# A change to a kernel

A Trainium2 kernel in Tile for eight cores. Each change is traced through the code before it is run; then its result is given, and at the end why.

## The inputs

From the reference program:

~~~python
kernel_name = 'mk_pixart_seq_d1_seqx_r4_af85eb'
~~~

The reference program's inputs, by name, type and shape, before any split over the cores:

~~~text
x: bfloat16 [4, 512, 256]
cond_1024: bfloat16 [4, 256]
ctx_1024: bfloat16 [4, 1601, 256]
L0_xcond_w_ada: bfloat16 [256, 2304]
L0_xcond_b_ada: bfloat16 [2304]
L0_xcond_w_qkv: bfloat16 [256, 768]
L0_xcond_b_qkv: bfloat16 [768]
L0_xcond_w_so: bfloat16 [256, 256]
L0_xcond_b_so: bfloat16 [256]
L0_xcond_w_q: bfloat16 [256, 256]
L0_xcond_b_q: bfloat16 [256]
L0_xcond_w_kv: bfloat16 [256, 512]
L0_xcond_b_kv: bfloat16 [512]
L0_xcond_w_co: bfloat16 [256, 256]
L0_xcond_b_co: bfloat16 [256]
L0_xcond_w_m1: bfloat16 [256, 2048]
L0_xcond_b_m1: bfloat16 [2048]
L0_xcond_w_m2: bfloat16 [1024, 256]
L0_xcond_b_m2: bfloat16 [256]
~~~

## The kernel

This version passes the check below. Parts that the changes do not touch are left out, as marked.

~~~python
from concourse import bass, mybir
from concourse.masks import make_identity
A = mybir.AluOpType
AF = mybir.ActivationFunctionType
ET = mybir.EngineType
F = mybir.dt.float32
B = mybir.dt.bfloat16
H = mybir.dt.float16
X = mybir.AxisListType.X
C = 256
HID = 1024
LC = 1601
NKT = 13
EPS = 1e-6
CSZ = [100] * 15 + [101]
SPL = [(0, 400), (400, 400), (800, 400), (1200, 401)]
MSC = 256.0
def input_shard_spec():
    bb = ("core_a", "core_b")
    return {
        "x": (bb, None, None),
        "cond_1024": (bb, None),
        "ctx_1024": (bb, None, None),
    }
def kernel(tc, ins, outs):
# ... lines 26 to 30 left out
    W = {k[len("L0_xcond_"):]: v for k, v in ins.items() if k.startswith("L0_xcond_")}
    with tc.sbuf_pool(name="const", bufs=1) as cp, \
# ... lines 33 to 36 left out
        def sbank(dt=F, n=512):
            return psS.tile([128, n if dt == F else 2 * n], dt, name="sb_", tag="S")
# ... lines 39 to 42 left out
        xt = cp.tile([128, 2, C], B, name="xt")
        condc = cp.tile([128, 2], B, name="condc")
        wada = cp.tile([128, 2, 9 * C], B, name="wada")
        wada_v = W["w_ada"][:, :].rearrange("(k p) n -> p k n", p=128)
        brow = cp.tile([96, 128], B, name="brow")
        nc.gpsimd.memset(brow[:], 0.0)
        rows = {}
        def brl(eng, key, ap, r0, n):
            eng.dma_start(out=brow[r0:r0 + n, :], in_=ap.rearrange("(r p) -> r p", p=128))
            rows[key] = r0
        def wload(name, eng, kk):
            n = W[name].shape[1]
            t = cp.tile([128, kk, n], B, name=name)
            eng.dma_start(out=t[:], in_=W[name][:, :].rearrange("(k p) n -> p k n", p=128))
            return t
        rv = lambda ap: ap.rearrange("(o n) -> o n", o=1)
        rowv = cp.tile([1, 9 * C], B, name="rowv")
        with nc.allow_non_contiguous_dma(reason="small"):
            nc.scalar.dma_start(out=condc[:], in_=cond[0, :].rearrange("(k p) -> p k", p=128))
        nc.scalar.dma_start(out=wada[:, :, 0:2 * C], in_=wada_v[:, :, 0:2 * C])
        wqkv = wload("w_qkv", nc.scalar, 2)
        nc.sync.dma_start(out=xt[64:128, :, :], in_=x[0, bass.ds(64 + 256 * h, 192), :].rearrange("(i p) c -> p i c", p=64)[:, 0:3:2, :])
        nc.sync.dma_start(out=xt[0:64, 0, :], in_=x[0, bass.ds(128 + 256 * h, 64), :])
        nc.sync.dma_start(out=xt[0:64, 1, :], in_=x[0, bass.ds(256 - 256 * h, 64), :])
        nc.sync.dma_start(out=rowv[0:1, 7 * C:9 * C], in_=rv(W["b_qkv"][0:512]))
        ctxs = cp.tile([128, NKT, C], B, name="ctxs")
        nc.sync.dma_start(out=ctxs[:, 0:12, :], in_=ctx[0, 0:1536, :].rearrange("(t p) c -> p t c", p=128))
        nc.sync.dma_start(out=ctxs[0:65, 12, :], in_=ctx[0, 1536:1601, :])
        brl(nc.gpsimd, "ada", W["b_ada"][:], 0, 18)
        brl(nc.gpsimd, "sv", W["b_qkv"][512:768], 32, 2)
        with nc.allow_non_contiguous_dma(reason="small"):
            nc.gpsimd.dma_start(out=brow[34:38, :].rearrange("a (j e) -> a j e", e=32)[:, :, 0:16],
                                in_=W["b_kv"][0:256].rearrange("(a j d) -> a j d", j=4, d=16))
        rows["ck"] = 34
        wkv = wload("w_kv", nc.sync, 2)
        nc.sync.dma_start(out=wada[:, :, 2 * C:3 * C], in_=wada_v[:, :, 2 * C:3 * C])
        wso = wload("w_so", nc.sync, 2)
        nc.sync.dma_start(out=rowv[0:1, 0:C], in_=rv(W["b_so"][:]))
        nc.sync.dma_start(out=rowv[0:1, 3 * C:6 * C].rearrange("o (g c) -> o g c", c=C),
                          in_=W["b_ada"][:].rearrange("(o g r c) -> o g r c", o=1, r=3, c=C)[:, :, 2, :])
        wq = wload("w_q", nc.sync, 2)
        nc.sync.dma_start(out=rowv[0:1, 6 * C:7 * C], in_=rv(W["b_q"][:]))
        nc.sync.dma_start(out=wada[:, :, 3 * C:6 * C], in_=wada_v[:, :, 3 * C:6 * C])
        wco = wload("w_co", nc.sync, 2)
        nc.sync.dma_start(out=rowv[0:1, C:2 * C], in_=rv(W["b_co"][:]))
        nc.sync.dma_start(out=wada[:, :, 6 * C:9 * C], in_=wada_v[:, :, 6 * C:9 * C])
        nc.sync.dma_start(out=rowv[0:1, 2 * C:3 * C], in_=rv(W["b_m2"][:]))
        brl(nc.sync, "cv", W["b_kv"][256:512], 64, 2)
        brl(nc.sync, "m1", W["b_m1"][:], 66, 16)
        wm1 = wload("w_m1", nc.sync, 2)
        wm2 = wload("w_m2", nc.sync, 8)
        padv = lambda t: t[0:1].rearrange("o a (j e) -> o (a j) e", e=32)
        rowh = rowv[0:1, 7 * C:9 * C].rearrange("o (w h d) -> o w h d", w=2, d=16)
        mhalf = cp.tile([128, 1], F, name="mhalf")
        nc.vector.memset(mhalf[:], -0.5)
        zt = cp.tile([128, 512], B, name="zt")
        nc.vector.memset(zt[:], 0.0)
        warm = cp.tile([128, 1], F, name="warm")
        nc.scalar.activation(out=warm[:], in_=mhalf[:], func=AF.Exp)
        ident = cp.tile([128, 128], B, name="ident")
        make_identity(nc, ident[:])
        wsq, wsk, wqp, wkp = [cp.tile([128, 2, 16, 32], B, name=nm) for nm in ("wsq", "wsk", "wqp", "wkp")]
        for t in (wsq, wsk, wkp, wqp):
            nc.vector.memset(t[:], 0.0)
        onesr = cp.tile([128, 128], B, name="onesr")
        nc.vector.memset(onesr[:], 1.0)
        onesb = cp.tile([8, 128], B, name="onesb")
        nc.vector.memset(onesb[:], 0.0)
        nc.vector.memset(onesb[:].rearrange("a (j e) -> a j e", e=32)[:, :, 16:19], 1.0)
        sqrow, skrow, cqrow = [cp.tile([128, 4, 128], B, name=nm) for nm in ("sqrow", "skrow", "cqrow")]
        nc.gpsimd.memset(sqrow[:], 0.0)
        nc.gpsimd.memset(skrow[:], 0.0)
        nc.gpsimd.memset(padv(skrow)[:, :, 16:17], MSC)
        t3s = cp.tile([128, 16, 32], H, name="t3s")
        nc.vector.memset(t3s[:], 0.0)
        svs = []
        for i in range(2):
            sv = cp.tile([128, 16, 17], B, name=f"sv{i}")
            nc.vector.memset(sv[:, :, 16:17], 1.0)
            svs.append(sv)
        cqz = [cp.tile([128, 4, 4, 128], B, name=f"cqz{i}") for i in range(2)]
        kT = cp.tile([128, 4, NKT * 128], B, name="kT")
        Vc = cp.tile([128, NKT, 16, 17], B, name="Vc")
        nident = cp.tile([128, 128], B, name="nident")
        t3b = [cp.tile([128, 4, 32], B, name=f"t3_{i}") for i in range(2)]
        qz = [[cp.tile([128, 128], B, name=f"qz{j}{e}") for e in range(2)] for j in range(4)]
        nc.vector.memset(cqz[0][:], 0.0)
        nc.vector.memset(kT[:, :, LC:], 0.0)
        identh = cp.tile([128, 128], H, name="identh")
        nc.vector.tensor_copy(out=identh[:], in_=ident[:])
        def const_pool():
            nc.gpsimd.memset(Vc[:, :, :, 16:17], 1.0)
            nc.gpsimd.tensor_scalar(out=nident[:], in0=ident[:], scalar1=-1.0, scalar2=0.0, op0=A.mult, op1=A.add)
            nc.gpsimd.memset(cqrow[:], 0.0)
            for t in t3b:
                nc.gpsimd.memset(t[:], 0.0)
            for j in range(4):
                for t in qz[j]:
                    nc.gpsimd.memset(t[:], 0.0)
        def padw(t, src, scale, eng):
            eng.tensor_scalar(out=t[:, :, :, 0:16], in0=src.rearrange("p k (h d) -> p k h d", d=16),
                              scalar1=scale, scalar2=0.0, op0=A.mult, op1=A.add)
        bcol = cp.tile([128, 96], F, name="bcol")
        bcolb = cp.tile([128, 96], B, name="bcolb")
        ce = cp.tile([128, 2], F, name="ce")
        csil = cp.tile([128, 2], B, name="csil")
        csb = cp.tile([128, 2, 128], B, name="csb")
        mc = cp.tile([128, 18], F, name="mc")
        def bias_cols(lo, hi):
            def f():
                bT = sbank(B)
                nc.tensor.transpose(bT[:, lo:hi], brow[lo:hi, :], ident[lo:hi, lo:hi])
                nc.vector.tensor_copy(out=bcol[:, lo:hi], in_=bT[:, lo:hi])
                nc.vector.tensor_copy(out=bcolb[:, lo:hi], in_=bT[:, lo:hi])
            return f
        def dummy(n):
            po = psO.tile([128, 512], F, name="pw", tag="O")
            for _ in range(n):
                nc.tensor.matmul(po[:], lhsT=zt[:, 0:128], rhs=zt[:], start=True, stop=True)
        def bias_ones():
            oT_ = sbank(B)
            nc.tensor.transpose(oT_[:, 0:8], onesb[:], ident[0:8, 0:8])
            r = rows["ck"]
            nc.vector.tensor_tensor(out=bcol[:, r:r + 4], in0=bcol[:, r:r + 4], in1=oT_[:, 0:4], op=A.add)
        def cond_silu():
            nc.scalar.activation(out=ce[:], in_=condc[:], func=AF.Exp, scale=-1.0)
            nc.vector.tensor_scalar(out=ce[:], in0=ce[:], scalar1=1.0, scalar2=None, op0=A.add)
            nc.vector.reciprocal(out=ce[:], in_=ce[:])
            nc.vector.tensor_tensor(out=csil[:], in0=ce[:], in1=condc[:], op=A.mult)
            nc.gpsimd.tensor_copy(out=csb[:], in_=csil[:].unsqueeze(2).to_broadcast([128, 2, 128]))
        def ada_cols(lo, hi):
            pm = sbank()
            for c in range(lo, hi):
                for k in range(2):
                    nc.tensor.matmul(pm[:, c:c + 1], lhsT=wada[:, k, c * 128:(c + 1) * 128],
                                     rhs=csil[:, k:k + 1], start=(k == 0), stop=(k == 1))
            nc.vector.tensor_tensor(out=mc[:, lo:hi], in0=pm[:, lo:hi], in1=bcol[:, lo:hi], op=A.add)
            nc.vector.tensor_scalar(out=mc[:, lo + 2:hi], in0=mc[:, lo + 2:hi], scalar1=1.0, scalar2=None, op0=A.add)
        gB = cp.tile([128, 3, C], B, name="gB")
        browg = cp.tile([1, 3, C], B, name="browg")
        wsog = cp.tile([128, 2, C], B, name="wsog")
        wcog = cp.tile([128, 2, C], B, name="wcog")
        wm2g = cp.tile([128, 8, C], B, name="wm2g")
        def gate_stages(gi, src, t, kk, key):
            o = 3 * gi + 2
            st = {}
            def a():
                pg = sbank()
                for k in range(2):
                    nc.tensor.matmul(pg[:, 0:C], lhsT=csb[:, k, :], rhs=wada[:, k, o * C:(o + 1) * C],
                                     start=(k == 0), stop=False)
                nc.tensor.matmul(pg[:, 0:C], lhsT=onesr[0:1, :], rhs=rowv[0:1, (3 + gi) * C:(4 + gi) * C], start=False, stop=True)
                nc.scalar.copy(out=gB[:, gi, :], in_=pg[:, 0:C])
            def mul(k):
                def f():
                    nc.gpsimd.tensor_tensor(out=t[:, k:k + 2, :], in0=src[:, k:k + 2, :],
                                            in1=gB[:, gi:gi + 1, :].to_broadcast([128, 2, C]), op=A.mult)
                return f
            def b():
                nc.gpsimd.tensor_tensor(out=browg[0:1, gi, :], in0=rowv[0:1, gi * C:(gi + 1) * C], in1=gB[0:1, gi, :], op=A.mult)
            def c():
                pr = sbank()
                for k in range(2):
                    nc.tensor.matmul(pr[0:1, 0:C], lhsT=bcolb[:, rows[key] + k:rows[key] + k + 1], rhs=t[:, k, :],
                                     start=(k == 0), stop=(k == 1))
                nc.vector.tensor_tensor(out=browg[0:1, gi, :], in0=browg[0:1, gi, :], in1=pr[0:1, 0:C], op=A.add)
            return [a] + [mul(k) for k in range(0, kk, 2)] + [b] + ([c] if key is not None else [])
        def ln_stages(src, i, ci, hT):
            st = {}
            def a():
                s6 = wp.tile([128, 6], F, name="st")
                mv = wp.tile([128, 2], F, name="mv")
                rs = wp.tile([128, 1], F, name="rs")
                nc.vector.bn_stats(out=s6[:], in_=src[:, i, :])
                nc.vector.bn_aggr(out=mv[:], in_=s6[:])
                nc.gpsimd.tensor_scalar(out=rs[:], in0=mv[:, 1:2], scalar1=EPS, scalar2=1.0, op0=A.add, op1=A.mult)
                nc.gpsimd.tensor_tensor(out=rs[:], in0=rs[:], in1=mhalf[:], op=A.pow)
                st["mv"], st["rs"] = mv, rs
            def b():
                xn = wp.tile([128, C], H, name="xn")
                nc.vector.tensor_scalar(out=xn[:], in0=src[:, i, :], scalar1=st["mv"][:, 0:1], scalar2=st["rs"][:],
                                        op0=A.subtract, op1=A.mult)
                st["xn"] = xn
            def c():
                pts = [sbank(H), sbank(H)] if i == 0 else [sbank(H)] * 2
                for k in range(2):
                    nc.tensor.transpose(pts[k][:, k * 128:(k + 1) * 128], st["xn"][:, k * 128:(k + 1) * 128], identh[:])
                def post():
                    for k in range(2):
                        i_ = pts[k][:, k * 128:(k + 1) * 128]
                        if k == 0 or i == 1:
                            nc.scalar.activation(out=hT[:, k, :], in_=i_, func=AF.Identity,
                                                 scale=mc[:, ci + 2 + k:ci + 3 + k], bias=mc[:, ci + k:ci + k + 1])
                        else:
                            nc.vector.tensor_scalar(out=hT[:, k, :], in0=i_, scalar1=mc[:, ci + 2 + k:ci + 3 + k],
                                                    scalar2=mc[:, ci + k:ci + k + 1], op0=A.mult, op1=A.add)
                return post
            return [a, b, c]
        def out_stages(get_po, i, wg, gi, src, dst):
            st = {}
            def a():
                ri = wp.tile([128, 16], F, name="ri")
                on = wp.tile([128, 16, 16], B, name="on")
                pov = get_po()[:, 0:272].rearrange("p (h e) -> p h e", e=17)
                nc.vector.reciprocal(out=ri[:], in_=pov[:, :, 16])
                nc.vector.tensor_tensor(out=on[:], in0=pov[:, :, 0:16], in1=ri[:].unsqueeze(2).to_broadcast([128, 16, 16]),
                                        op=A.mult)
                st["on"] = on
            def b():
                onf = st["on"][:].rearrange("p h d -> p (h d)")
                pt = sbank(B)
                for k in range(2):
                    nc.tensor.transpose(pt[:, k * 128:(k + 1) * 128], onf[:, k * 128:(k + 1) * 128], ident[:])
                def post():
                    oT = wp.tile([128, 256], B, name="oT")
                    nc.scalar.copy(out=oT[:], in_=pt[:, 0:256])
                    st["oT"] = oT
                return post
            def c():
                px = sbank()
                for k in range(2):
                    nc.tensor.matmul(px[:, 0:C], lhsT=st["oT"][:, k * 128:(k + 1) * 128], rhs=wg()[:, k, :],
                                     start=(k == 0), stop=False)
                nc.tensor.matmul(px[:, 0:C], lhsT=onesr[0:1, :], rhs=browg[0:1, gi, :], start=False, stop=True)
                return lambda: nc.vector.tensor_tensor(out=dst[:, i, :], in0=px[:, 0:C], in1=src[:, i, :], op=A.add)
            return [a, b, c]
        x1 = cp.tile([128, 2, C], F, name="x1")
        x2 = cp.tile([128, 2, C], F, name="x2")
        x3 = cp.tile([128, 2, C], B, name="x3")
        hT2 = [cp.tile([128, 2, 128], H, name=f"hT2_{i}") for i in range(2)]
        def proj(wt, hT, pq, a, last=True):
            for k in range(2):
                nc.tensor.matmul(pq, lhsT=wt[:, k, 4 * a:4 * a + 4, :].rearrange("p j e -> p (j e)"), rhs=hT[:, k, :],
                                 start=(k == 0), stop=(k == 1 and last))
        def front_stages(i):
            hT1 = cp.tile([128, 2, 128], H, name=f"hT1_{i}")
            sq = cp.tile([128, 4, 128], H, name=f"sq{i}")
            sk = cp.tile([128, 4, 128], H, name=f"sk{i}")
            mx = cp.tile([128, 4, 4], F, name=f"mx{i}")
            Ps = cp.tile([128, 4, 4, 128], B, name=f"Ps{i}")
            st = {}
            L = ln_stages(xt, i, 0, hT1)
            def mk_proj(wt, row, dst, eng):
                def f():
                    pq = sbank()
                    for a in range(4):
                        proj(wt, hT1, pq[:, a * 128:(a + 1) * 128], a, last=False)
                        nc.tensor.matmul(pq[:, a * 128:(a + 1) * 128], lhsT=row[:, a, :], rhs=onesr[:], start=False, stop=True)
                    return lambda: eng(out=dst[:].rearrange("p a q -> p (a q)"), in_=pq[:])
                return f
            L.append(mk_proj(wsq, sqrow, sq, nc.scalar.copy))
            L.append(mk_proj(wsk, skrow, sk, nc.vector.tensor_copy if i == 0 else nc.scalar.copy))
            def fv():
                pv = sbank()
                for k in range(2):
                    nc.tensor.matmul(pv[:, 0:C], lhsT=hT1[:, k, :], rhs=wqkv[:, k, 2 * C:3 * C], start=(k == 0), stop=(k == 1))
                return lambda: nc.scalar.copy(out=svs[i][:, :, 0:16], in_=pv[:, 0:C].rearrange("p (h d) -> p h d", d=16))
            def mk_s(j):
                def f():
                    ps = sbank()
                    for a in range(4):
                        nc.tensor.matmul(ps[:, a * 128:(a + 1) * 128], lhsT=sq[32 * j:32 * j + 16, a, :],
                                         rhs=sk[32 * j:32 * j + 16, a, :], start=True, stop=True, tile_position=(32 * j, 0))
                    return lambda: nc.vector.tensor_reduce(out=mx[:, :, j], in_=ps[:].rearrange("p (a k) -> p a k", a=4), axis=X, op=A.max)
                return f
            L += [mk_s(0), mk_s(1), mk_s(2), mk_s(3), fv]
            sqa = cp.tile([128, 4, 128], H, name=f"sqa{i}")
            def ft():
                nc.vector.tensor_scalar(out=t3s[:, :, 16], in0=mx[:].rearrange("p a j -> p (a j)"), scalar1=-1.0 / MSC,
                                        scalar2=None, op0=A.mult)
# ... lines 313 to 323 left out
                def post():
                    sqf = sqa[:].rearrange("p a q -> p (a q)")
                    if i == 1:
                        nc.scalar.copy(out=sqf, in_=pq2[0][:])
                    else:
                        nc.scalar.copy(out=sqf[:, 0:256], in_=pq2[0][:, 0:256])
                        nc.vector.tensor_copy(out=sqf[:, 256:512], in_=pq2[1][:, 0:256])
                return post
            def mk_st(j):
                def f():
                    ps = sbank()
                    for a in range(4):
                        nc.tensor.matmul(ps[:, a * 128:(a + 1) * 128], lhsT=sk[32 * j:32 * j + 17, a, :],
                                         rhs=sqa[32 * j:32 * j + 17, a, :], start=True, stop=True, tile_position=(32 * j, 0))
                    return lambda: nc.scalar.activation(out=Ps[:, j, :, :].rearrange("p a q -> p (a q)"), in_=ps[:], func=AF.Exp)
                return f
            L += [ft, fqa] + [mk_st(j) for j in range(4)]
            def fpv():
                po = sbank()
                for hh in range(16):
                    nc.tensor.matmul(po[:, hh * 17:hh * 17 + 17], lhsT=Ps[:, hh % 4, hh // 4, :], rhs=svs[i][:, hh, :],
                                     start=True, stop=True)
                st["po"] = po
            L.append(fpv)
            L += out_stages(lambda: st["po"], i, lambda: wsog, 0, xt, x1)
            L += ln_stages(x1, i, 6, hT2[i])
            def mk_fcq(e):
                def f():
                    pq = sbank()
                    for aa in range(2):
                        a = 2 * e + aa
                        o_ = pq[:, aa * 128:(aa + 1) * 128]
                        proj(wqp, hT2[i], o_, a, last=False)
                        nc.tensor.matmul(o_, lhsT=cqrow[:, a, :], rhs=onesr[:], start=False, stop=True)
                    def post():
                        for j in range(4):
                            o_ = cqz[i][32 * j:32 * j + 32, j, 2 * e:2 * e + 2, :].rearrange("p a q -> p (a q)")
                            (nc.scalar.copy if e == 0 or i == 1 else nc.vector.tensor_copy)(out=o_, in_=pq[32 * j:32 * j + 32, 0:256])
                    return post
                return f
            L += [mk_fcq(0), mk_fcq(1)]
            return L
        def run(f):
            p = f()
            if callable(p):
                p()
        po_x = [None, None]
        def back_stages(i):
            hT3 = cp.tile([128, 2, 128], H, name=f"hT3_{i}")
            gT = cp.tile([128, 8, 128], B, name=f"gT{i}")
            rm = rows["m1"]
            L = out_stages(lambda: po_x[i], i, lambda: wcog, 1, x1, x2)
            L += ln_stages(x2, i, 12, hT3)
            st = {}
            def mlp_mm(q4):
                def f():
                    if q4 == 0:
                        pu = psY.tile([128, 1024], F, name="pu", tag="Y")
                        pg0 = psY.tile([128, 1024], F, name="pg0", tag="Y")
                        st["pu"], st["pg"] = pu, pg0
                    for half in range(2):
                        for cc in range(4):
                            c = 4 * q4 + cc
                            dst = st["pu"] if half == 0 else st["pg"]
                            for k in range(2):
                                nc.tensor.matmul(dst[:, c * 128:(c + 1) * 128],
                                                 lhsT=wm1[:, k, half * HID + c * 128:half * HID + (c + 1) * 128],
                                                 rhs=hT3[:, k, :], start=(k == 0), stop=(k == 1))
                return f
            def mlp_act(c0):
                def f():
                    for c in range(c0, c0 + 4):
                        sl_ = wp.tile([128, 128], B, name="sl_", bufs=8)
                        nc.scalar.activation(out=sl_[:], in_=st["pu"][:, c * 128:(c + 1) * 128], func=AF.Silu,
                                             bias=bcol[:, rm + c:rm + c + 1])
                        nc.vector.scalar_tensor_tensor(out=gT[:, c, :], in0=st["pg"][:, c * 128:(c + 1) * 128],
                                                       scalar=bcol[:, rm + 8 + c:rm + 9 + c], in1=sl_[:], op0=A.add, op1=A.mult)
                return f
            def mlp2():
                pz = sbank()
                for c in range(8):
                    nc.tensor.matmul(pz[:, 0:C], lhsT=gT[:, c, :], rhs=wm2g[:, c, :], start=(c == 0), stop=False)
                nc.tensor.matmul(pz[:, 0:C], lhsT=onesr[0:1, :], rhs=browg[0:1, 2, :], start=False, stop=True)
                nc.vector.tensor_tensor(out=x3[:, i, :], in0=pz[:, 0:C], in1=x2[:, i, :], op=A.add)
            M = [mlp_mm(0), mlp_act(0), mlp_mm(1), mlp_act(4), mlp2]
            return L, M
        ctxT = cp.tile([128, 2, NKT * 128], B, name="ctxT")
        def ctx_t(g, eng):
            def f():
                pt = psY.tile([128, 2048], B, name="pt", tag="Y")
                pv = pt[:, 0:1024].rearrange("p (t k n) -> p t k n", t=4, k=2)
                tn = 4 if g < 3 else 1
                n = 128 if g < 3 else 65
                for t in range(tn):
                    for k in range(2):
                        nc.tensor.transpose(pv[:, t, k, 0:n], ctxs[0:n, 4 * g + t, k * 128:(k + 1) * 128], ident[0:n, 0:n])
                for k in range(2):
                    o_ = ctxT[:, k, 512 * g:512 * g + tn * 128].rearrange("p (t n) -> p t n", n=128)
                    eng(out=o_[:, :, 0:n], in_=pv[:, 0:tn, k, 0:n])
            return f
        def k_piece(a, chunks, big, dve=False):
            def f():
                r = rows["ck"] + a
                pk = psY.tile([128, 1024], F, name="pk", tag="Y") if big else sbank()
                s0 = chunks[0][0]
                for (c0, cn) in chunks:
                    for k in range(2):
                        nc.tensor.matmul(pk[:, c0 - s0:c0 - s0 + cn], lhsT=wkp[:, k, 4 * a:4 * a + 4, :].rearrange("p j e -> p (j e)"),
                                         rhs=ctxT[:, k, c0:c0 + cn], start=(k == 0), stop=(k == 1))
                n = chunks[-1][0] + chunks[-1][1] - s0
                if dve:
                    nc.vector.tensor_scalar(out=kT[:, a, s0:s0 + n], in0=pk[:, 0:n], scalar1=bcol[:, r:r + 1], scalar2=None, op0=A.add)
                else:
                    nc.scalar.activation(out=kT[:, a, s0:s0 + n], in_=pk[:, 0:n], func=AF.Identity, bias=bcol[:, r:r + 1])
            return f
        KCH = [(0, 512), (512, 512), (1024, 512), (1536, 65)]
        def v_piece(t, big, eng):
            def f():
                pv = psY.tile([128, 1024], F, name="pv", tag="Y") if big else sbank()
                tn = 2 if t < 12 else 1
                n = 128 if t < 12 else 65
                for e in range(tn):
                    for k in range(2):
                        nc.tensor.matmul(pv[0:n, e * C:(e + 1) * C], lhsT=ctxT[:, k, (t + e) * 128:(t + e) * 128 + n],
                                         rhs=wkv[:, k, C:2 * C], start=(k == 0), stop=(k == 1))
                eng(out=Vc[0:n, t:t + tn, :, 0:16], in_=pv[0:n, 0:tn * C].rearrange("p (t h d) -> p t h d", t=tn, d=16))
            return f
        vcp, acp = nc.vector.tensor_copy, nc.scalar.copy
        units = [(i, hh) for i in range(2) for hh in range(16)]
        nu = len(units)
        m12 = [cp.tile([128, 16, 16], F, name=f"m12_{i}") for i in range(2)]
        ust = [{} for _ in units]
        def a_start(n):
            ust[n]["cand"] = wp.tile([128, 128], F, name="cand", bufs=3)
            ust[n]["S"] = [None] * 4
        def a_mm(n, k):
            i, hh = units[n]
            s0, sn = SPL[k]
            ps = sbank()
            ust[n]["S"][k] = ps
            nc.tensor.matmul(ps[:, 0:sn], lhsT=cqz[i][:, hh % 4, hh // 4, :], rhs=kT[:, hh // 4, s0:s0 + sn], start=True, stop=True)
        def a_max(n, k, e0):
            ps = ust[n]["S"][k]
            o = CSZ[4 * k] * e0
            for e in range(e0, e0 + 2):
                gi = 4 * k + e
                nc.vector.max(out=ust[n]["cand"][:, gi * 8:gi * 8 + 8], in_=ps[:, o:o + CSZ[gi]])
                o += CSZ[gi]
        def a_tail(n, k):
            i, hh = units[n]
            s = ust[n]
            m = m12[i]
            if k == 0:
                nc.vector.max(out=m[:, hh, 0:8], in_=s["cand"][:])
            elif k == 1:
                s["cand2"] = wp.tile([128, 128], F, name="cand2", bufs=3)
                nc.vector.match_replace(out=s["cand2"][:], in_to_replace=m[:, hh, 0:8], in_values=s["cand"][:], imm_value=-3.0e38)
            elif k == 2:
                nc.vector.max(out=m[:, hh, 8:16], in_=s["cand2"][:])
                th = wp.tile([128, 4], F, name="th", bufs=3)
                t3 = t3b[n % 2][:, hh % 4, :]
                g = nc.gpsimd
                t = m[:, hh, 15:16]
                g.tensor_scalar(out=th[:, 1:2], in0=t, scalar1=-1.0, scalar2=t, op0=A.mult, op1=A.max)
                g.tensor_scalar(out=th[:, 0:1], in0=m[:, hh, 0:1], scalar1=t, scalar2=th[:, 1:2], op0=A.subtract, op1=A.add)
                g.tensor_scalar(out=th[:, 0:1], in0=th[:, 0:1], scalar1=2e-6, scalar2=t, op0=A.mult, op1=A.subtract)
                g.tensor_copy(out=t3[:, 16:17], in_=th[:, 0:1])
                g.tensor_tensor(out=th[:, 2:3], in0=th[:, 0:1], in1=t3[:, 16:17], op=A.subtract)
                g.tensor_copy(out=t3[:, 17:18], in_=th[:, 2:3])
                g.tensor_tensor(out=th[:, 3:4], in0=th[:, 2:3], in1=t3[:, 17:18], op=A.subtract)
                g.tensor_copy(out=t3[:, 18:19], in_=th[:, 3:4])
        def make_qa(n):
            i, hh = units[n]
            a, j = hh // 4, hh % 4
            pa = sbank()
            nc.tensor.matmul(pa[:, 0:128], lhsT=ident[:], rhs=cqz[i][:, j, a, :], start=True, stop=False)
            nc.tensor.matmul(pa[:, 0:128], lhsT=t3b[n % 2][:].rearrange("p j e -> p (j e)"), rhs=ident[:], start=False, stop=True)
            ust[n]["pa"] = pa
        def evac_qa(n):
            i, hh = units[n]
            a, j = hh // 4, hh % 4
            nc.scalar.copy(out=qz[j][a % 2][32 * j:32 * j + 32, :], in_=ust[n]["pa"][32 * j:32 * j + 32, 0:128])
        HALF = [(0, 7), (7, 6)]
        def b_st(n, e, dve):
            i, hh = units[n]
            a, j = hh // 4, hh % 4
            t0, tn = HALF[e]
            py = psY.tile([128, 1024], F, name="py", tag="Y")
            ust[n]["py%d" % e] = py
            for t in range(tn):
                nc.tensor.matmul(py[:, t * 128:(t + 1) * 128], lhsT=kT[:, a, (t0 + t) * 128:(t0 + t + 1) * 128],
                                 rhs=qz[j][a % 2][:], start=(t % 4 == 0), stop=dve, skip_group_check=True)
        def b_w(n, e, dve):
            nn = HALF[e][1] * 128
            Wt = wp.tile([128, 1024], B, name="Wt", bufs=4)
            ust[n]["w%d" % e] = Wt
            py = ust[n]["py%d" % e]
            if dve:
                nc.scalar.activation(out=Wt[:, 0:nn], in_=py[:, 0:nn], func=AF.Exp)
            else:
                nc.scalar.activation(out=Wt[:, 0:nn], in_=py[:, 0:nn], func=AF.Relu, scale=-1.0e6)
        def b_add(n, e):
            nn = HALF[e][1] * 128
            py = ust[n]["py%d" % e]
            for c0 in range(0, nn, 512):
                cn = min(512, nn - c0)
                nc.tensor.matmul(py[:, c0:c0 + cn], lhsT=nident[:], rhs=ust[n]["w%d" % e][:, c0:c0 + cn], start=False, stop=True,
                                 skip_group_check=True)
        def b_e(n, e, dve):
            t0, tn = HALF[e]
            nn = tn * 128
            py = ust[n]["py%d" % e]
            if e == 0:
                ust[n]["P"] = wp.tile([128, NKT * 128], B, name="P", bufs=3)
            P = ust[n]["P"][:, t0 * 128:t0 * 128 + nn]
            if dve:
                nc.vector.scalar_tensor_tensor(out=P, in0=py[:, 0:nn], scalar=0.0, in1=ust[n]["w%d" % e][:, 0:nn],
                                               op0=A.is_ge, op1=A.mult)
            else:
                nc.scalar.activation(out=P, in_=py[:, 0:nn], func=AF.Exp)
        def b_pv(n, lo, hi):
            i, hh = units[n]
            if hh == 0 and lo == 0:
                po_x[i] = psO.tile([128, 512], F, name="po", tag="O")
            po = po_x[i]
            for t in range(lo, hi):
                m = 128 if t < 12 else 65
                nc.tensor.matmul(po[:, hh * 17:hh * 17 + 17], lhsT=ust[n]["P"][0:m, t * 128:(t + 1) * 128],
                                 rhs=Vc[0:m, t, hh, :], start=(t == 0), stop=(t == NKT - 1))
        if True:
# ... lines 554 to 567 left out
            def pads():
                nc.gpsimd.tensor_scalar(out=padv(cqrow)[:, :, 0:16], in0=rowv[0:1, 6 * C:7 * C].rearrange("o (h d) -> o h d", d=16),
                                        scalar1=0.25, scalar2=0.0, op0=A.mult, op1=A.add)
                padw(wqp, wq[:], 0.25, nc.gpsimd)
                nc.gpsimd.memset(cqz[1][:], 0.0)
            d = lambda n: (lambda: dummy(n))
            F1 = front_stages(1)
            held = {}
            def pe(k):
                def f():
                    held[k] = F1[k]()
                return f
            def po(k):
                return lambda: held.pop(k)()
            pro = {
                2: [d(4), F1[0]], 3: [bias_cols(32, 38)], 4: [d(3)], 5: [], 6: [], 7: [ctx_t(0, acp)],
                8: [ctx_t(1, acp)], 9: [ctx_t(2, acp), ctx_t(3, acp)], 10: [d(2)],
                11: [lambda: padw(wkp, wkv[:, :, 0:C], 1.0, nc.vector), bias_ones, pads, g0[0], F1[1], d(1)],
                12: [], 13: [k_piece(0, KCH[0:2], True, True), g0[1], g0[2], pe(2)], 14: [],
                15: [po(2), k_piece(0, KCH[2:4], True, True), g0[3]],
                16: [pe(3), po(3)], 17: [pe(4), po(4)], 18: [lambda: ada_cols(6, 10), d(1)],
                19: [v_piece(0, True, acp), pe(5), pe(6)], 20: [po(5), po(6), v_piece(2, True, acp)],
                21: [v_piece(4, True, acp), v_piece(6, True, acp)], 22: [pe(7), po(7), d(2)],
            }
            for k, f in enumerate(F0):
                if k < 2:
                    continue
                run(f)
                for g in pro.get(k, []):
                    g()
            kp = [k_piece(a, c, True) for a in (1, 2, 3) for c in (KCH[0:2], KCH[2:4])]
            fill = kp[0:2] + [v_piece(t, True, acp) for t in (8, 10, 12)] + kp[2:]
            front = F1[8:] + [bias_cols(64, 82)] + gate_stages(1, wco, wcog, 2, "cv") + [lambda: ada_cols(12, 16)]
            front += gate_stages(2, wm2, wm2g, 8, None)
            post = None
            LAG = 3
            tick = 0
            a_start(0)
            a_mm(0, 0)
            for n in range(nu + LAG + 1):
                v = n - LAG
                hasv = 0 <= v < nu
                dve = v >= nu - LAG
                nv = v + 1
                hasn = 0 <= nv < nu
                ndve = nv >= nu - LAG
                for k in range(4):
                    if k == 1 and 0 <= n - 2 < nu:
                        make_qa(n - 2)
                    if hasv:
# ... lines 618 to 620 left out
                        elif k == 1:
                            if not dve:
                                b_add(v, 0)
                            b_w(v, 1, dve)
                        elif k == 2:
                            if not dve:
                                b_add(v, 1)
                            b_e(v, 0, dve)
                    if k == 1 and 0 <= n - 2 < nu:
                        evac_qa(n - 2)
                    if k == 3:
                        if hasn:
                            b_st(nv, 0, ndve)
                        if hasv:
                            b_e(v, 1, dve)
                    if 0 <= v - 1 < nu:
                        if k == 1:
                            b_pv(v - 1, 0, 7)
                        elif k == 2:
                            b_pv(v - 1, 7, NKT)
                            if units[v - 1] == (0, 15):
                                bs0, mlp0 = back_stages(0)
                                front[0:0] = bs0
                    if n < nu:
                        if k < 3:
                            a_mm(n, k + 1)
                        elif n + 1 < nu:
                            a_start(n + 1)
                            a_mm(n + 1, 0)
                    tl = (n - 1) if k == 0 and 0 <= n - 1 < nu else None
                    if tl is not None:
                        a_tail(tl, 0)
                    if n < nu:
                        a_max(n, k, 0)
                    if tl is not None:
                        a_tail(tl, 1)
                    if n < nu:
                        a_max(n, k, 2)
                    if tl is not None:
                        a_tail(tl, 2)
                    if post is not None:
                        post()
                        post = None
                    if fill:
                        fill.pop(0)()
                    if front and (k in (2, 3) or n < 2):
                        post = front.pop(0)()
                        post = post if callable(post) else None
                    tick += 1
            for f in fill + front:
                run(f)
            bs1, mlp1_ = back_stages(1)
            for k, f in enumerate(bs1):
                run(f)
                if k < len(mlp0):
                    mlp0[k]()
            for f in mlp1_:
                f()
        region.__exit__(None, None, None)
        every = cp.tile([128, 8, 2, C], B, name="every")
        with tc.collective(replica_groups=[list(range(8))], shared_outs=[every[:]], sems=1) as cc:
            (recv,) = cc.sems
            cc.remote_dma_broadcast_einops(every[:].rearrange("p r i c -> p r (i c)"), x3[:].rearrange("p i c -> p (i c)"),
                                           remote_sem=recv, repeat="R p f -> S p R f")
            cc.wait_inc(recv, 16, acquire=[every[:]])
        ov = out[:, :, :].rearrange("b (t p) c -> p (b t) c", p=128)
        nc.sync.dma_start(out=ov[64:128], in_=every[64:128].rearrange("p r i c -> p (r i) c"))
        ov4 = out[:, :, :].rearrange("b (t p) c -> p b t c", p=128)
        ev4 = every[:].rearrange("p (b h) i c -> p b (h i) c", h=2)
        for b in range(4):
            (nc.scalar, nc.gpsimd)[b % 2].dma_start(out=ov4[0:64, b, 1:4, :], in_=ev4[0:64, b, 0:3, :])
        nc.sync.dma_start(out=ov4[0:64, :, 0, :], in_=ev4[0:64, :, 3, :])
~~~

## The check

Each version is built for the chip and then run in the instruction-level simulator with its race detector on. The run must end, and the outputs must be finite and agree with the reference within bounds. A version can fail by a data race, a semaphore race, a deadlock, NaN or inf, wrong values, a read of memory that it has not written, or a refusal by the build. The simulator fills memory that was never written with NaN and refuses most reads of bytes that still belong to an earlier tile. Tile gives a tile its slot at its first write; tiles of one tag take their slots in the order in which the code first writes them, while other ready work may be reordered; a deadlock over slots is found when the kernel is built.

## Change 1, to the kernel above

~~~diff
--- before.py
+++ after.py
@@ -88,7 +88,8 @@
         nc.sync.dma_start(out=wada[:, :, 6 * C:9 * C], in_=wada_v[:, :, 6 * C:9 * C])
         nc.sync.dma_start(out=rowv[0:1, 2 * C:3 * C], in_=rv(W["b_m2"][:]))
         brl(nc.sync, "cv", W["b_kv"][256:512], 64, 2)
-        brl(nc.sync, "m1", W["b_m1"][:], 66, 16)
+        bm1r = cp.tile([1, 16, 128], B, name="bm1r")
+        nc.sync.dma_start(out=bm1r[:].rearrange("o r p -> o (r p)"), in_=rv(W["b_m1"][:]))
         wm1 = wload("w_m1", nc.sync, 2)
         wm2 = wload("w_m2", nc.sync, 8)
         padv = lambda t: t[0:1].rearrange("o a (j e) -> o (a j) e", e=32)
@@ -268,7 +269,7 @@
             return [a, b, c]
         x1 = cp.tile([128, 2, C], F, name="x1")
         x2 = cp.tile([128, 2, C], F, name="x2")
-        x3 = cp.tile([128, 2, C], B, name="x3")
+        x3 = [cp.tile([128, C], B, name=f"x3_{i}") for i in range(2)]
         hT2 = [cp.tile([128, 2, 128], H, name=f"hT2_{i}") for i in range(2)]
         def proj(wt, hT, pq, a, last=True):
             for k in range(2):
@@ -371,42 +372,38 @@
         def back_stages(i):
             hT3 = cp.tile([128, 2, 128], H, name=f"hT3_{i}")
             gT = cp.tile([128, 8, 128], B, name=f"gT{i}")
-            rm = rows["m1"]
             L = out_stages(lambda: po_x[i], i, lambda: wcog, 1, x1, x2)
             L += ln_stages(x2, i, 12, hT3)
-            st = {}
-            def mlp_mm(q4):
-                def f():
-                    if q4 == 0:
-                        pu = psY.tile([128, 1024], F, name="pu", tag="Y")
-                        pg0 = psY.tile([128, 1024], F, name="pg0", tag="Y")
-                        st["pu"], st["pg"] = pu, pg0
-                    for half in range(2):
-                        for cc in range(4):
-                            c = 4 * q4 + cc
-                            dst = st["pu"] if half == 0 else st["pg"]
-                            for k in range(2):
-                                nc.tensor.matmul(dst[:, c * 128:(c + 1) * 128],
-                                                 lhsT=wm1[:, k, half * HID + c * 128:half * HID + (c + 1) * 128],
-                                                 rhs=hT3[:, k, :], start=(k == 0), stop=(k == 1))
-                return f
-            def mlp_act(c0):
-                def f():
-                    for c in range(c0, c0 + 4):
-                        sl_ = wp.tile([128, 128], B, name="sl_", bufs=8)
-                        nc.scalar.activation(out=sl_[:], in_=st["pu"][:, c * 128:(c + 1) * 128], func=AF.Silu,
-                                             bias=bcol[:, rm + c:rm + c + 1])
-                        nc.vector.scalar_tensor_tensor(out=gT[:, c, :], in0=st["pg"][:, c * 128:(c + 1) * 128],
-                                                       scalar=bcol[:, rm + 8 + c:rm + 9 + c], in1=sl_[:], op0=A.add, op1=A.mult)
+            st = {"u": {}, "g": {}}
+            def mm(q4, half, pool):
+                def f():
+                    t = sbank() if pool is None else pool.tile([128, 1024], F, name="pm", tag="Y")
+                    st["ug"[half]][q4] = t
+                    for cc in range(4):
+                        c = 8 * half + 4 * q4 + cc
+                        o_ = t[:, cc * 128:(cc + 1) * 128]
+                        nc.tensor.matmul(o_, lhsT=bm1r[0:1, c, :], rhs=onesr[0:1, :], start=True, stop=False)
+                        for k in range(2):
+                            nc.tensor.matmul(o_, lhsT=wm1[:, k, c * 128:(c + 1) * 128], rhs=hT3[:, k, :], start=False, stop=(k == 1))
+                return f
+            def silu(q4):
+                def f():
+                    t = wp.tile([128, 512], B, name="sl_", bufs=4)
+                    st["s%d" % q4] = t
+                    nc.scalar.activation(out=t[:], in_=st["u"][q4][:, 0:512], func=AF.Silu)
+                return f
+            def mul(q4):
+                def f():
+                    nc.vector.tensor_tensor(out=gT[:, 4 * q4:4 * q4 + 4, :].rearrange("p c n -> p (c n)"), in0=st["s%d" % q4][:],
+                                            in1=st["g"][q4][:, 0:512], op=A.mult)
                 return f
             def mlp2():
                 pz = sbank()
+                nc.tensor.matmul(pz[:, 0:C], lhsT=onesr[0:1, :], rhs=browg[0:1, 2, :], start=True, stop=False)
                 for c in range(8):
-                    nc.tensor.matmul(pz[:, 0:C], lhsT=gT[:, c, :], rhs=wm2g[:, c, :], start=(c == 0), stop=False)
-                nc.tensor.matmul(pz[:, 0:C], lhsT=onesr[0:1, :], rhs=browg[0:1, 2, :], start=False, stop=True)
-                nc.vector.tensor_tensor(out=x3[:, i, :], in0=pz[:, 0:C], in1=x2[:, i, :], op=A.add)
-            M = [mlp_mm(0), mlp_act(0), mlp_mm(1), mlp_act(4), mlp2]
-            return L, M
+                    nc.tensor.matmul(pz[:, 0:C], lhsT=gT[:, c, :], rhs=wm2g[:, c, :], start=False, stop=(c == 7))
+                return lambda: nc.vector.tensor_tensor(out=x3[i][:], in0=pz[:, 0:C], in1=x2[:, i, :], op=A.add)
+            return L, dict(mm=mm, silu=silu, mul=mul, mlp2=mlp2)
         ctxT = cp.tile([128, 2, NKT * 128], B, name="ctxT")
         def ctx_t(g, eng):
             def f():
@@ -492,6 +489,29 @@
                 g.tensor_copy(out=t3[:, 17:18], in_=th[:, 2:3])
                 g.tensor_tensor(out=th[:, 3:4], in0=th[:, 2:3], in1=t3[:, 17:18], op=A.subtract)
                 g.tensor_copy(out=t3[:, 18:19], in_=th[:, 3:4])
+        zc = [cp.tile([128, 16], F, name=f"zc{i}") for i in range(2)]
+        okc = [cp.tile([128, 1], B, name=f"okc{i}") for i in range(2)]
+        flag = cp.tile([1, 1], mybir.dt.int32, name="flag")
+        def z_cand(i):
+            st = {}
+            def a():
+                d_ = wp.tile([128, 16, 16], F, name="zd")
+                st["d"] = d_
+                nc.gpsimd.tensor_tensor(out=d_[:], in0=m12[i][:], in1=m12[i][:, :, 15:16].to_broadcast([128, 16, 16]), op=A.subtract)
+            def b():
+                nc.scalar.activation(out=st["d"][:], in_=st["d"][:], func=AF.Exp)
+            def c():
+                nc.vector.tensor_reduce(out=zc[i][:], in_=st["d"][:], axis=X, op=A.add)
+            return [a, b, c]
+        def z_check(i):
+            pov = po_x[i][:, 0:272].rearrange("p (h e) -> p h e", e=17)
+            dz = wp.tile([128, 16], F, name="dz")
+            tz = wp.tile([128, 16], F, name="tz")
+            nc.gpsimd.tensor_scalar(out=tz[:], in0=zc[i][:], scalar1=0.004, scalar2=0.0, op0=A.mult, op1=A.add)
+            nc.vector.tensor_tensor(out=dz[:], in0=pov[:, :, 16], in1=zc[i][:], op=A.subtract)
+            nc.vector.scalar_tensor_tensor(out=dz[:], in0=dz[:], scalar=0.0, in1=tz[:], op0=A.abs_max, op1=A.is_le)
+            with nc.allow_low_precision(reason="counts up to 16 are exact"):
+                nc.vector.tensor_reduce(out=okc[i][:], in_=dz[:], axis=X, op=A.add)
         def make_qa(n):
             i, hh = units[n]
             a, j = hh // 4, hh % 4
@@ -597,7 +617,7 @@
                     g()
             kp = [k_piece(a, c, True) for a in (1, 2, 3) for c in (KCH[0:2], KCH[2:4])]
             fill = kp[0:2] + [v_piece(t, True, acp) for t in (8, 10, 12)] + kp[2:]
-            front = F1[8:] + [bias_cols(64, 82)] + gate_stages(1, wco, wcog, 2, "cv") + [lambda: ada_cols(12, 16)]
+            front = F1[8:] + [bias_cols(64, 66)] + gate_stages(1, wco, wcog, 2, "cv") + [lambda: ada_cols(12, 16)]
             front += gate_stages(2, wm2, wm2g, 8, None)
             post = None
             LAG = 3
@@ -640,7 +660,7 @@
                             b_pv(v - 1, 7, NKT)
                             if units[v - 1] == (0, 15):
                                 bs0, mlp0 = back_stages(0)
-                                front[0:0] = bs0
+                                front[0:0] = bs0[0:1] + [lambda: z_check(0)] + bs0[1:]
                     if n < nu:
                         if k < 3:
                             a_mm(n, k + 1)
@@ -661,32 +681,105 @@
                     if post is not None:
                         post()
                         post = None
+                    if n == 17 and k == 1:
+                        front[0:0] = z_cand(0)
                     if fill:
                         fill.pop(0)()
                     if front and (k in (2, 3) or n < 2):
                         post = front.pop(0)()
                         post = post if callable(post) else None
                     tick += 1
-            for f in fill + front:
-                run(f)
-            bs1, mlp1_ = back_stages(1)
-            for k, f in enumerate(bs1):
-                run(f)
-                if k < len(mlp0):
-                    mlp0[k]()
-            for f in mlp1_:
-                f()
+                    if n == nu and k == 1:
+                        zc1 = z_cand(1)
+                        zc1[0]()
+                    if n == nu + 1 and k == 0:
+                        zc1[1]()
+                    if n == nu + 1 and k == 2:
+                        zc1[2]()
+                        mlp0["mm"](0, 0, None)()
+                    if n == nu + 1 and k == 3:
+                        mlp0["mm"](0, 1, None)()
+                    if n == nu + 2 and k == 1:
+                        mlp0["mm"](1, 0, None)()
+                        mlp0["silu"](0)()
+                        mlp0["silu"](1)()
+            assert not fill and not front
+            bs1, mlp1 = back_stages(1)
+            run(bs1[0])
+            mlp0["mm"](1, 1, psY)()
+            run(bs1[1])
+            mlp0["mul"](0)()
+            z_check(1)
+            run(bs1[2])
+            run(bs1[3])
+            mlp0["mul"](1)()
+            pf = sbank()
+            for i in range(2):
+                nc.tensor.matmul(pf[0:1, 0:1], lhsT=okc[i][:], rhs=onesr[:, 0:1], start=(i == 0), stop=(i == 1))
+            nc.vector.tensor_scalar(out=flag[:], in0=pf[0:1, 0:1], scalar1=4095.5, scalar2=None, op0=A.is_lt)
+            run(bs1[4])
+            run(mlp0["mlp2"])
+            run(bs1[5])
         region.__exit__(None, None, None)
-        every = cp.tile([128, 8, 2, C], B, name="every")
-        with tc.collective(replica_groups=[list(range(8))], shared_outs=[every[:]], sems=1) as cc:
-            (recv,) = cc.sems
-            cc.remote_dma_broadcast_einops(every[:].rearrange("p r i c -> p r (i c)"), x3[:].rearrange("p i c -> p (i c)"),
-                                           remote_sem=recv, repeat="R p f -> S p R f")
-            cc.wait_inc(recv, 16, acquire=[every[:]])
+        bad = nc.values_load(flag[0:1, 0:1], min_val=0, max_val=1)
+        with tc.If(bad != 0, preferred_fallthrough_block=False):
+            Ss = cp.tile([128, LC], F, name="Ss")
+            R1 = cp.tile([128, LC], F, name="R1")
+            for i in range(2):
+                for hh in range(16):
+                    n = 16 * i + hh
+                    for e in range(2):
+                        py = psY.tile([128, 1024], F, name="py", tag="Y")
+                        for s0, sn in ((0, 512), (512, 512 if e == 0 else 65)):
+                            o = 1024 * e + s0
+                            nc.tensor.matmul(py[:, s0:s0 + sn], lhsT=cqz[i][:, hh % 4, hh // 4, :], rhs=kT[:, hh // 4, o:o + sn],
+                                             start=True, stop=True)
+                        m = 1024 if e == 0 else LC - 1024
+                        nc.scalar.copy(out=Ss[:, 1024 * e:1024 * e + m], in_=py[:, 0:m])
+                    mm8 = wp.tile([128, 16], F, name="mm8")
+                    nm = wp.tile([128, 1], F, name="nm")
+                    nc.vector.max(out=mm8[:, 0:8], in_=Ss[:])
+                    nc.vector.match_replace(out=R1[:], in_to_replace=mm8[:, 0:8], in_values=Ss[:], imm_value=-3.0e38)
+                    nc.vector.max(out=mm8[:, 8:16], in_=R1[:])
+                    nc.vector.match_replace(out=R1[:], in_to_replace=mm8[:, 8:16], in_values=R1[:], imm_value=-3.0e38)
+                    nc.vector.tensor_scalar(out=nm[:], in0=mm8[:, 0:1], scalar1=-1.0, scalar2=None, op0=A.mult)
+                    nc.scalar.activation(out=Ss[:], in_=Ss[:], func=AF.Exp, bias=nm[:])
+                    Pq = wp.tile([128, NKT * 128], B, name="P", bufs=3)
+                    nc.vector.scalar_tensor_tensor(out=Pq[:, 0:LC], in0=R1[:], scalar=-2.9e38, in1=Ss[:], op0=A.is_lt, op1=A.mult)
+                    P = wp.tile([128, NKT * 128], B, name="P", bufs=3)
+                    ust[n]["P"] = P
+                    for t0 in range(0, NKT, 7):
+                        pt = psY.tile([128, 2048], B, name="pt", tag="Y")
+                        for t in range(t0, min(t0 + 7, NKT)):
+                            mt = 128 if t < 12 else 65
+                            nc.tensor.transpose(pt[0:mt, (t - t0) * 128:(t - t0 + 1) * 128], Pq[:, t * 128:t * 128 + mt], ident[:])
+                        for t in range(t0, min(t0 + 7, NKT)):
+                            mt = 128 if t < 12 else 65
+                            nc.scalar.copy(out=P[0:mt, t * 128:(t + 1) * 128], in_=pt[0:mt, (t - t0) * 128:(t - t0 + 1) * 128])
+                    b_pv(n, 0, NKT)
+                bs, ml = back_stages(i)
+                for f in bs:
+                    run(f)
+                if i == 0:
+                    for f in (ml["mm"](0, 0, None), ml["mm"](0, 1, None), ml["silu"](0), ml["mul"](0), ml["mm"](1, 0, None),
+                              ml["mm"](1, 1, None), ml["silu"](1), ml["mul"](1), ml["mlp2"]):
+                        run(f)
+        every = [cp.tile([128, 8, C], B, name=f"every{i}") for i in range(2)]
         ov = out[:, :, :].rearrange("b (t p) c -> p (b t) c", p=128)
-        nc.sync.dma_start(out=ov[64:128], in_=every[64:128].rearrange("p r i c -> p (r i) c"))
-        ov4 = out[:, :, :].rearrange("b (t p) c -> p b t c", p=128)
-        ev4 = every[:].rearrange("p (b h) i c -> p b (h i) c", h=2)
-        for b in range(4):
-            (nc.scalar, nc.gpsimd)[b % 2].dma_start(out=ov4[0:64, b, 1:4, :], in_=ev4[0:64, b, 0:3, :])
-        nc.sync.dma_start(out=ov4[0:64, :, 0, :], in_=ev4[0:64, :, 3, :])
+        def tail_mlp():
+            with tc.manual_schedule(engines={ET.PE, ET.Activation, ET.DVE}):
+                for f in (mlp1["mm"](0, 0, None), mlp1["mm"](0, 1, None), mlp1["mm"](1, 0, psY), mlp1["mm"](1, 1, psY),
+                          mlp1["silu"](0), mlp1["mul"](0), mlp1["silu"](1), mlp1["mul"](1), mlp1["mlp2"]):
+                    run(f)
+        with tc.collective(replica_groups=[list(range(8))], shared_outs=[every[0][:], every[1][:]], sems=2) as cc:
+            r0, r1 = cc.sems
+            cc.remote_dma_broadcast_einops(every[0][:], x3[0][:], remote_sem=r0, repeat="R p f -> S p R f")
+            tail_mlp()
+            cc.remote_dma_broadcast_einops(every[1][:], x3[1][:], remote_sem=r1, repeat="R p f -> S p R f")
+            cc.wait_inc(r0, 16, acquire=[every[0][:]])
+            nc.sync.dma_start(out=ov[64:128, 0:16:2, :], in_=every[0][64:128])
+            nc.scalar.dma_start(out=ov[0:64, 1:16:2, :], in_=every[0][0:64])
+            cc.wait_inc(r1, 16, acquire=[every[1][:]])
+        nc.sync.dma_start(out=ov[64:128, 1:16:2, :], in_=every[1][64:128])
+        nc.scalar.dma_start(out=ov[0:64, 2:16:4, :], in_=every[1][0:64, 0:8:2, :])
+        nc.sync.dma_start(out=ov[0:64, 0:16:4, :], in_=every[1][0:64, 1:8:2, :])
~~~

### Trace

1. Hunks in order.
   - `bm1r` [1,16,128] replaces `brow` rows 66..81 for `b_m1`.
   - `x3` becomes two tiles, `x3_0` and `x3_1`.
   - `back_stages` returns `mm`, `silu`, `mul`, `mlp2`. The bias enters by a K=1 matmul, with PSUM tags S and Y, and `sl_` becomes [128,512] with 4 bufs.
   - `z_cand`, `z_check`, `zc`, `okc` and `flag` are new.
   - `bias_cols(64, 82)` becomes `(64, 66)`.
   - `front` gains `z_check(0)` and `z_cand(0)`.
   - The MLP of half 0 is spread over the loop's end, followed by `flag`.
   - A `tc.If(bad != 0)` recomputes attention and calls `back_stages` again.
   - The MLP of half 1 moves into `tail_mlp` inside the collective. `every` is split, with two semaphores and new output DMAs.

2. `bm1r`: is every row written before it is read? One sync DMA writes all 2048 values. `mm` reads `bm1r[0:1, c, :]` with c = 8*half + 4*q4 + cc, which is 0..3 first and 12..15 last. The `wm1` columns start at c*128, so half 1 starts at 1024 = HID, as before. The operands are K=1, M=128, N=128, bf16 in SBUF, with output in PSUM. Column group 66..81 of `bcol` loses its writer, and its only readers, the `rm` expressions, are removed too. Closed.

3. Accumulation in `mm`: four groups share one 512-column bank. Each runs start, two adds and stop before the next group's start. The next start clears bits only, and no earlier group accumulates again. `mlp2` starts with the bias row and stops at c == 7, as one group. Sound.

4. Does `assert not fill and not front` hold?
   - F1 has 3+2+4+1+2+4+1+3+3+2 = 25 stages, so `F1[8:]` gives 17.
   - `front` = 17 + 1 + 4 + 1 + 6 = 29. `z_cand` adds 3, and `bs0` with the check adds 7, giving 39.
   - Pops available: n = 0,1 give 8, and n = 2..35 give 68, so 76.
   - `fill` holds 2+3+4 = 9 against 144 chances.

   The assert holds. The `bs0` list enters at n = 19, k = 2 and its seven entries end at n = 22, k = 2, with the last `post` one k later. `mlp0["mm"](0, 0, None)` is at n = 33, after `hT3_0` is complete.

5. Candidate sums: is `m12` complete when `z_cand` reads it? `a_tail(15, .)` runs at n = 16, k = 0, and `z_cand(0)` enters at n = 17. `a_tail(31, .)` runs at n = 32, k = 0, and `zc1[0]()` at n = 32, k = 1. `z_check(0)` is popped at n = 19, k = 3, after `b_pv(15, 7, NKT)` at n = 19, k = 2. `z_check(1)` follows the loop, whose n = 35, k = 2 is the last `b_pv(31, ...)`. GpSimd touches only `m12`, `zc`, `tz` and `d_`, all SBUF. The PSUM read of `pov` is on VectorE. Nothing is read early.

6. `flag`: 128 partitions * 16 * 2 = 4096 is the full count, and the test is `is_lt` 4095.5. Each `okc` value is at most 16, which is exact in bf16, and the block carries `allow_low_precision`. The PSUM accumulation is fp32 and the int32 output is 0 or 1. Fits.

7. PSUM slots at the loop's end: do u0, g0 and u1 on tag S block anything? The S bufs count is in lines left out. `make_qa` ends at n = 33, k = 1, and the last `a_mm` is at n = 31, so only these three tiles compete from n = 33, k = 2. Even with two slots, `silu(0)` needs only u0, so it frees one for u1. g0 goes at `mul(0)`, and only one other S tile, `pt`, is written between. No cycle.

8. The If body, data first. `Ss` columns 0..1023 and 1024..1600 are copied. `Pq[:, 0:LC]` is written, and the last transpose reads 1536..1600. `P` is written on 65 partitions for t = 12 and `b_pv` reads 65. `po_x[i]` is renewed at hh == 0. `Ss` and `R1` cost 6404 bytes each, small against the free space that the printed tiles suggest. No unwritten read.

9. The If body, tiles. `bs, ml = back_stages(i)` is a second call for i = 0 and i = 1. It executes `hT3 = cp.tile([128, 2, 128], H, name=f"hT3_{i}")` again in pool `cp`, opened with `bufs=1`. Does this give the same tile? It does not: each `tile()` is a new tile. Names act as tags here: `hT1_0` and `hT1_1` come from the same variable and both live in `cp`, while `wp` tiles such as `xn` rotate on one name. So the second `hT3_i` shares the single slot with the first.

10. For i = 0: the old `hT3_0` is last read by `mlp0["mm"](1, 1, psY)`, before the If. The old `gT0` is last read by `run(mlp0["mlp2"])`, also before it. Both are released, and the new ones can take the slots. This half is fine.

11. For i = 1: the old `hT3_1` is written by `run(bs1[5])` before the If. Its readers are the closures in `mlp1`, bound to the old tile. They run only in `tail_mlp`: `mlp1["mm"](0, 0, None)` and three more, after the If. The new `hT3_1` gets its first write inside the If, in the `post` of the last entry of `bs` (`nc.scalar.activation(out=hT[:, k, :], ...)`). That write needs the one slot, so it waits for the old tile's release, which waits for all four `mm` calls of `tail_mlp`.

12. Could `tail_mlp`'s matmuls be ordered before the If? The If is one discrete scheduling unit and cannot interleave with outside work. The `tail_mlp` tiles come from S and Y after the If's own S and Y tiles in code order, so on those tags they are first written later. The If waits for the old `hT3_1` to be released, and that release waits for matmuls behind the If. The cycle holds whether or not `bad` is true at run time, since slots are assigned at build.

13. The new `gT1`: inside the If no MLP runs for i = 1 (`if i == 0:`), so the second `gT1` is never written and takes no slot. Only `hT3_1` closes a cycle. Even without it, the tail would use the old hidden state after a recompute, a mistake only on the taken branch.

14. Remaining places, briefly.
    - Output mapping: i = 0 of core r = 2b + h on partitions 0..63 belongs at block 4b+1+2h = 2r+1, which is `1:16:2`. i = 1 gives 4b+2 for even r and 4b for odd r, matching `2:16:4` and `0:16:4`. Partitions 64..127 use 2r+i.
    - Each `every` tile has its own semaphore and `wait_inc` before its reads.
    - The tail's second broadcast follows `mlp2`'s write of `x3[1]`.

    These hold.

15. Weighing: the arithmetic, coverage and output mapping close. The one fault is the repeated `hT3_1` in a one-buffer pool, with the old tile still needed after the If. It is met on every schedule, at build, before any value is computed. The remaining doubt is whether a repeated name in `cp` really rotates. The forecast is a slot deadlock found when the kernel is built.

Verdict before the run: it deadlocks (chance of passing: 14 in 100).

### Result

The version deadlocked.

~~~text
concourse.bass_interp.DeadlockException: Deadlock detected!
Tile hT3_1_5657 (needed by I-3632, BassTileConditionalBlock from kernel.py::725) is waiting for a slot of tag 'hT3_1' (without tag= or offset=, a tile's tag is its name) of pool 'const' (bufs=1); all of that tag's slots are held by hT3_1_3551.
If the tiles on a line above must be live at the same time, raise bufs= for their tag or give some of them another tag.
Core 0, ins I-5692, InstRemoteDMABroadcastHostgenTriggerAnt from kernel.py::776 deadlocked waiting for instruction I-4695, InstTensorTensor from kernel.py::405 to complete in instruction I-5692
Core 0, ins I-5696, InstMatmult from kernel.py::385 deadlocked waiting for instruction I-5683, InstMatmult from kernel.py::230 to start in instruction I-5696
Core 0, ins I-5697, InstMatmult from kernel.py::387 deadlocked waiting for instruction I-5683, InstMatmult from kernel.py::230 to start in instruction I-5697
Core 0, ins I-5697, InstMatmult from kernel.py::387 deadlocked waiting for instruction I-5696, InstMatmult from kernel.py::385 to start in instruction I-5697
Core 0, ins I-5698, InstMatmult from kernel.py::387 deadlocked waiting for instruction I-5683, InstMatmult from kernel.py::230 to start in instruction I-5698
Core 0, ins I-5698, InstMatmult from kernel.py::387 deadlocked waiting for instruction I-5697, InstMatmult from kernel.py::387 to start in instruction I-5698
Core 0, ins I-5699, InstMatmult from kernel.py::385 deadlocked waiting for instruction I-5683, InstMatmult from kernel.py::230 to start in instruction I-5699
Core 0, ins I-5699, InstMatmult from kernel.py::385 deadlocked waiting for instruction I-5698, InstMatmult from kernel.py::387 to start in instruction I-5699
Core 0, ins I-5700, InstMatmult from kernel.py::387 deadlocked waiting for instruction I-569
~~~

## Trying a fix

Steps 9, 11 and 12 found this fault: `hT3_1_5657`, needed by the If `I-3632`, waits for the one `const` slot that `hT3_1_3551` holds for `tail_mlp`. Both `back_stages(1)` calls need one shared `hT3_1`, which also carries the recomputed state; `gT` repeats the same slip.

~~~diff
--- before.py
+++ after.py
@@ -370,7 +370,9 @@
                 p()
         po_x = [None, None]
+        hT3s = [cp.tile([128, 2, 128], H, name=f"hT3_{i}") for i in range(2)]
+        gTs = [cp.tile([128, 8, 128], B, name=f"gT{i}") for i in range(2)]
         def back_stages(i):
-            hT3 = cp.tile([128, 2, 128], H, name=f"hT3_{i}")
-            gT = cp.tile([128, 8, 128], B, name=f"gT{i}")
+            hT3 = hT3s[i]
+            gT = gTs[i]
             L = out_stages(lambda: po_x[i], i, lambda: wcog, 1, x1, x2)
             L += ln_stages(x2, i, 12, hT3)
~~~

With one tile per half, the write of `hT3_1` in the If overwrites the existing tile and needs no new slot, so it waits only for earlier accesses. `tail_mlp` then reads the old state when `bad` is 0 and the recomputed one otherwise. The tile names and sizes stay, so space does not grow. The remaining risk is a fault that the deadlock hid, in the conditional block, the scheduled tail or the two broadcasts; a pass is likelier than not. Chance of passing: 76 in 100.

The patched version stopped with an error in the simulator.

~~~text
concourse.bass_interp.WorkerFailure: Worker process crashed during simulation: 1 (exit code 1), 2 (exit code 1), 3 (exit code 1), 4 (exit code 1), 5 (exit code 1), 6 (exit code 1), 7 (exit code 1), 8 (exit code 1)
Worker 1 raised NotImplementedError: DVE TensorScalarPtr wait:S[Pool_88]>=196 out=[dt.float32@dz_2374_set:[[16, 128], [1, 16]]] in=[dt.float32@dz_2374_set:[[16, 128], [1, 16]], 0, dt.float32@tz_2375_set:[[16, 128], [1, 16]]] op0=AluOpType.abs_max reverse0=False op1=AluOpType.is_le reverse1=False apply_transpose=False is_tensor_scalar_addr=False is_scalar_tensor_tensor=True is_tensor_tensor_scan=False negate_second_output=False  update:S[DVE_88]++1 layer=timed_kernel: abs_max has no VectorE implementation on trn2 (neuron-cc rejects it); use GpSimd
(The other workers' errors are in this exception's `raised`, and on stderr.)
~~~

### A second try, on top of the first

The first fault is gone: the slot message no longer appears and the run reaches the simulator, where a fault that the deadlock hid now shows. Worker 1 raised an error, and workers 1 to 8 stopped. The named instruction reads `dz_2374_set` and `tz_2375_set`, 128 partitions by 16, with `op0=AluOpType.abs_max` and `op1=AluOpType.is_le`. That is the `scalar_tensor_tensor` in `z_check`, new in the change, and the message says that `abs_max` has no VectorE implementation on trn2. No other printed line uses `abs_max`. A repair has to supply the same magnitude. The message offers GpSimd, but max(-1 * dz, dz) equals |dz| exactly and stays on VectorE. A second VectorE instruction then compares it with `tz`, so the 0.004 bound and the count keep their meaning.

~~~diff
--- before.py
+++ after.py
@@ -512,5 +512,6 @@
             nc.gpsimd.tensor_scalar(out=tz[:], in0=zc[i][:], scalar1=0.004, scalar2=0.0, op0=A.mult, op1=A.add)
             nc.vector.tensor_tensor(out=dz[:], in0=pov[:, :, 16], in1=zc[i][:], op=A.subtract)
-            nc.vector.scalar_tensor_tensor(out=dz[:], in0=dz[:], scalar=0.0, in1=tz[:], op0=A.abs_max, op1=A.is_le)
+            nc.vector.scalar_tensor_tensor(out=dz[:], in0=dz[:], scalar=-1.0, in1=dz[:], op0=A.mult, op1=A.max)
+            nc.vector.tensor_tensor(out=dz[:], in0=dz[:], in1=tz[:], op=A.is_le)
             with nc.allow_low_precision(reason="counts up to 16 are exact"):
                 nc.vector.tensor_reduce(out=okc[i][:], in_=dz[:], axis=X, op=A.add)
~~~

The two instructions replace the refused one with multiply, max and a comparison, and both work elementwise in place on `dz`, whose order Tile keeps. No tile is added. Each `okc` entry still counts up to 16, and 4096 still clears `flag`. The code after `z_check`, with the If, `tail_mlp` and both broadcasts, has not yet been shown to run, so a race or wrong values there remain the main risk, smaller than the chance of a pass. Chance of passing: 77 in 100.

The patched version passed the check.

The run confirms both edits together. The first alone stopped at `abs_max`, the second alone was not run, and the patched version was not run on a chip. `gT` did not need its part of the first edit: the old `gT0` is released before the If, and the second `gT1` is never written there (steps 10 and 13). The patch cures both faults: one `hT3_1` serves both calls and the tail, and the magnitude test keeps its bound. It gives up no part of the change, and costs one more VectorE instruction per `z_check`. The output does not show whether the If was taken, so the recompute path is not proven.

## Why change 1 failed

The deciding rule comes from the message: without `tag=` or `offset=` a tile's tag is its name, so in pool `const` with `bufs=1` each name has one slot. Asking for it twice is harmless where the first tile's last use comes earlier, as for `hT3_0`; the old `hT3_1` is still read after the If that needs its slot. Before the change the same `hT3` line stood in `back_stages`, but the function was called once per half, so no name asked for the slot twice.

The deadlock hid a second fault with a rule of its own. The simulator's message states it: `abs_max` has no VectorE implementation on trn2, and neuron-cc rejects it. The kernel before the change had no `z_check`, and no printed line of it uses `abs_max`. The slot deadlock stopped the version first, so this instruction was reached only once the first edit had removed the second request for the `hT3_1` slot. The first edit cures the deadlock. The second writes the magnitude as the larger of -`dz` and `dz`, which is exact, and leaves the comparison with `tz` to a separate instruction.

On a chip. The build stops while the instructions are being ordered, so no program exists and nothing reaches a chip.

The trace in hindsight. The forecast was right. Steps 9, 11 and 12 decided it, and they hold. Two wordings are too loose: step 1 puts `flag` behind the MLP of half 0, while `run(mlp0["mlp2"])` stands after it, and step 15's "The one fault" leaves out both the fault that step 13 names and the refused `abs_max`. Step 5 places the PSUM read of `z_check` on VectorE, but no step looked at its `abs_max` line, which the first try's run then refused.

The result settles the doubt of step 15: a repeated name does share one slot. Step 7, for which the depth of tag S is left out, is borne out by the patched version, which keeps those S tiles and their order.

Step 13's fault, the tail reading the old hidden state on the taken branch, stands in the failing code and was not run. The patched version lacks it, since the If writes the same `hT3s[1]` that `mlp1` reads.

To carry over. When a change calls a stage-building function a second time, list each named tile it creates in a `bufs=1` pool, and check that the first tile's last reader is ahead of the second tile's first write, above all when that write sits inside an If scheduled as one unit. Check too that the engine of each new instruction has the ALU operation it names.
